# A change to a kernel

A Trainium2 kernel in raw Bass. Each change is traced through the code before it is run; then its result is given, and at the end why.

## The inputs

The reference program's inputs, by name, type and shape:

~~~text
x: float32 [64, 3, 96, 96]
cls_tok: float32 [1, 1, 192]
L0_tok_W: float32 [192, 768]
L0_tok_b: float32 [192]
L0_attn_W_Q: float32 [12, 192, 64]
L0_attn_b_Q: float32 [12, 64]
L0_attn_W_K: float32 [12, 192, 64]
L0_attn_b_K: float32 [12, 64]
L0_attn_W_V: float32 [12, 192, 64]
L0_attn_b_V: float32 [12, 64]
L0_attn_W_O: float32 [12, 64, 192]
L0_attn_b_O: float32 [192]
L0_ffn_gate_w: float32 [192, 8]
L0_ffn_gate_b: float32 [8]
L0_ffn_w1: float32 [8, 192, 768]
L0_ffn_b1: float32 [8, 768]
L0_ffn_w2: float32 [8, 768, 192]
L0_ffn_b2: float32 [8, 192]
~~~

## The kernel

This version passes the check below. Parts that the changes do not touch are left out, as marked.

~~~python
import concourse.bass as bass
from concourse import mybir
from contextlib import ExitStack
def vit_tower_kernel(nc, x, cls_tok, tok_w, tok_b, w_q, b_q, w_k, b_k, w_v, b_v, w_o, b_o,
                     gate_w, gate_b, w1, b1, w2, b2, out):
    fp32, bf16 = mybir.dt.float32, mybir.dt.bfloat16
    fp32r = mybir.dt.float32r
    i32, u32 = mybir.dt.int32, mybir.dt.uint32
    ALU = mybir.AluOpType
    ACT = mybir.ActivationFunctionType
    AX = mybir.AxisListType
    P = 128
    NI, C, IMG, _ = x.shape
    D, F_IN = tok_w.shape
    KER = 16
    STEP = IMG // KER
    T = STEP * STEP + 1
    H, _, DH = w_q.shape
    HD = H * DH
    E, _, F = w1.shape
# ... lines 21 to 26 left out
    TT = G3 * T
    NT = -(-NI // G3)
    NIT = NT // 2
    NTOK = NI * T
    NPAD = NT * TT
    LAST = NTOK - (NT - 1) * TT
    HC = H // 2
    HB = 4
    NG = H // HB
    KH = F // P
    W2T = 2 * TT
    ROW = D + 2
    REGION = NTOK + P
    NTILE = (2 * NTOK - E) // P + E
# ... lines 41 to 44 left out
    assert NTILE % U == 0 and NT % 2 == 0 and ROWS_A * NI == P
# ... lines 46 to 48 left out
    bqkv_split = nc.dram_tensor("bqkv_split", [2, 3 * HD], fp32).ap()
# ... lines 50 to 52 left out
    with ctx:
        def sb(name, shape, dt=fp32):
            return ctx.enter_context(nc.sbuf_tensor(name, shape, dt))
        def sem(name):
            return ctx.enter_context(nc.semaphore(name))
        bank = [ctx.enter_context(nc.psum_tensor(f"bank{i}", [P, 512], fp32)) for i in range(8)]
        ident = sb("ident", [P, P])
        identb = sb("identb", [TT, TT], bf16)
        mask = sb("mask", [TT, HB * TT], bf16)
        tri = sb("tri", [TT, TT], bf16)
        onesb = sb("onesb", [TT, P], bf16)
        mhalf = sb("mhalf", [P, 1])
        iota8 = sb("iota8", [P, E])
        idtab = sb("idtab", [P, NT])
        tokens = sb("tokens", [P, 2 * E * F])
# ... lines 68 to 72 left out
        assert 4 * NPAD <= 2 * E * F
        wo = sb("wo", [P, HC, D])
        gw0, gw1 = sb("gw0", [P, E]), sb("gw1", [D1 + 1, E])
        w1s = sb("w1s", [P, 2 * E * F])
        xin = [w1s[:, g * C * KER * IMG:(g + 1) * C * KER * IMG] for g in range(2)]
        XE = 2 * C * KER * IMG
        wtok = w1s[:, XE:XE + KF * D].rearrange("p (k d) -> p k d", k=KF)
        tokb, bo = (w1s[:, XE + KF * D + n * D:XE + KF * D + (n + 1) * D] for n in range(2))
        w1a = w1s[:, 0:E * F].rearrange("p (e f) -> p e f", e=E)
        w1b = w1s[:, E * F:2 * E * F].rearrange("p (e f) -> p e f", e=E)
# ... lines 83 to 98 stand in the diff
        w_acc0 = sem("w_acc0")
        const_pool, const_dve = sem("const_pool"), sem("const_dve")
        N_W = 10
        xq_in = [sem(f"xq_in{u}") for u in range(U)]
        with ExitStack() as ca:
            def sba(name, shape, dt=fp32):
                return ca.enter_context(nc.sbuf_tensor(name, shape, dt))
# ... lines 106 to 110 left out
            wraw = sba("wraw", [P, 2, 3 * HD])
            maskf = sba("maskf", [TT, HB * TT])
            trif = sba("trif", [TT, TT])
            BW = 3 * HD // 96
# ... lines 115 to 148 left out
            def _(sp):
# ... lines 150 to 165 left out
                for n, w in enumerate((w_q, w_k, w_v)):
                    cols = slice(n * HD, (n + 1) * HD)
                    sp.dma_start(wraw[:, 0, cols].rearrange("c (h e) -> c h e", h=H),
                                  w[:, 0:P, :].rearrange("h c e -> c h e")).then_inc(ld_w, 16)
                    for r in range(2):
                        sp.dma_start(wraw[r * D1:(r + 1) * D1, 1, cols].rearrange("c (h e) -> c h e", h=H),
# ... lines 172 to 203 left out
            def _(act):
                for k in range(KF):
                    act.wait_ge(wt_full, k + 1)
                    nc.scalar.copy(wtok[:, k, :], bank[k][:, 0:D]).then_inc(wt_out, 1)
                for s in range(TILES_A + 3):
                    if s < TILES_A:
# ... lines 210 to 212 left out
                        nc.scalar.copy(pxt[s % 2][:, 0:4, :], bank[2 * (s % 2)][:, :]).then_inc(px_act, 1)
                    if s == 2:
                        act.wait_ge(cls_full, 1)
                        act.wait_ge(const_pool, 5)
                        for part, rows, off in ((XHI, P, 0), (XH1, D1, P), (XHL, D1, P)):
                            last = nc.scalar.copy(xp[0:rows, part, 0:NTOK].rearrange("c (b t) -> c b t", t=T)[:, :, 0],
                                                  bank[7][0:rows, off:off + NI])
                        last.then_inc(xt_out, 1)
                    m = s - 8
                    if 0 <= m < 6:
                        act.wait_ge(ld_w, 16 * N_W)
                        cols = slice(m % 3 * HD, (m % 3 + 1) * HD)
                        nc.scalar.copy(wp[:, (WHI, WHH)[m // 3], cols], wraw[:, m // 3, cols]).then_inc(whi_done, 1)
                    n = s - 3
                    if n >= 0:
                        g, pj = divmod(n, STEP)
                        act.wait_ge(lt_done, n + 1)
                        for part, rows, off in ((XHI, P, 0), (XH1, D1, P), (XHL, D1, P)):
                            last = nc.scalar.copy(columns(n, part, 0, rows),
                                                  bank[6 + n % 2][0:rows, off:off + P].rearrange("c (r b) -> c r b", r=ROWS_A))
                        last.then_inc(xt_out, 1)
                act.wait_ge(bhl_in, 16)
                nc.scalar.copy(wp[D1:D1 + 2, WL1, :], wraw[D1:D1 + 2, 1, :])
                act.wait_ge(w_acc0, 16)
            @block.gpsimd
            def _(pool):
# ... lines 239 to 252 left out
                m4 = maskf[:, :].rearrange("q (h k) -> q h k", h=HB)
                m5 = maskf[:, :].rearrange("q (h b k) -> q h b k", h=HB, b=G3)
                pool.affine_select(out=m4, in_=m4, compare_op=ALU.is_ge, fill=CAUSAL, base=0,
                                   pattern=[[0, HB], [-1, TT]], channel_multiplier=1).then_inc(pool_link, 1)
                pool.wait_ge(pool_link, 4)
                pool.affine_select(out=m5, in_=m5, compare_op=ALU.is_ge, fill=FAR, base=T - 1,
                                   pattern=[[0, HB], [T, G3], [0, T]], channel_multiplier=-1).then_inc(pool_link, 1)
                pool.wait_ge(pool_link, 5)
                pool.affine_select(out=m5, in_=m5, compare_op=ALU.is_ge, fill=FAR, base=0,
                                   pattern=[[0, HB], [-T, G3], [0, T]], channel_multiplier=1).then_inc(pool_link, 1)
# ... lines 263 to 269 left out
                pool.tensor_scalar(ve[2][0:NI, :], mv[2][0:NI, 1:2], EPS, None, ALU.add).then_inc(pool_link, 1)
# ... lines 271 to 273 left out
                pool.tensor_tensor(clsbo[:, :], clsr[:, :], bo[0:NI, :], ALU.add).then_inc(cls_bo, 1)
                for n in range(TILES_A):
                    g, pj = divmod(n, STEP)
                    pool.wait_ge(mv_done, n + 1)
                    pool.tensor_scalar(ve[n % 2][:, :], mv[n % 2][:, 1:2], EPS, None, ALU.add).then_inc(pool_link, 1)
# ... lines 279 to 282 left out
                    pool.tensor_tensor(hbo[g % 2][:, pj, :], hraw[n % 2][:, :], bo[:, :], ALU.add).then_inc(hbo_done, 1)
            @block.vector
            def _(dve):
# ... lines 286 to 304 left out
                def low_tokens(n):
                    dve.wait_ge(xt_out, n + 2)
                    src = bank[6 + n % 2]
                    nc.vector.tensor_tensor(columns(n, XLO, 0, P), src[:, 0:P].rearrange("c (r b) -> c r b", r=ROWS_A),
                                            columns(n, XHI, 0, P).bitcast(fp32), ALU.subtract)
                    nc.vector.tensor_tensor(columns(n, XHL, D1, P), src[0:D1, P:2 * P].rearrange("c (r b) -> c r b", r=ROWS_A),
                                            columns(n, XH1, 0, D1).bitcast(fp32), ALU.subtract).then_inc(xt_low, 1)
                for s in range(TILES_A + 4):
                    if s == 3:
                        dve.wait_ge(xt_out, 1)
                        cls = xp[:, :, 0:NTOK].rearrange("c n (b t) -> c n b t", t=T)[:, :, :, 0]
                        nc.vector.tensor_tensor(cls[:, XLO, :], bank[7][:, 0:NI], cls[:, XHI, :].bitcast(fp32), ALU.subtract)
                        nc.vector.tensor_tensor(cls[D1:P, XHL, :], bank[7][0:D1, P:P + NI],
                                                cls[0:D1, XH1, :].bitcast(fp32), ALU.subtract).then_inc(xt_low, 1)
                    if s == 8:
                        dve.wait_ge(ld_bqkv, 48)
                        link(nc.vector.tensor_copy(bhl[:, 0, :].bitcast(fp32r), braw[:, :]))
                        nc.vector.tensor_tensor(bhl[:, 1, :].bitcast(fp32r), braw[:, :], bhl[:, 0, :], ALU.subtract).then_inc(bhl_done, 1)
                    m = s - 9
                    if 0 <= m < 6:
                        dve.wait_ge(whi_done, m + 1)
                        cols = slice(m % 3 * HD, (m % 3 + 1) * HD)
                        rows = (P, D1)[m // 3]
                        nc.vector.tensor_tensor(wp[0:rows, (WLO, WL1)[m // 3], cols], wraw[0:rows, m // 3, cols],
                                                wp[0:rows, (WHI, WHH)[m // 3], cols].bitcast(fp32), ALU.subtract)
                    if s == 1:
                        dve.wait_ge(cls_rs, 1)
                        dve.wait_ge(cls_mv, 1)
                        nc.vector.tensor_scalar(clsn[:, :], clsr[:, :], mv[2][0:NI, 0:1], rs[2][0:NI, 0:1],
                                                ALU.subtract, ALU.mult).then_inc(cls_xn, 1)
# ... lines 335 to 352 left out
                    if 0 <= n < TILES_A:
# ... lines 354 to 356 left out
                        nc.vector.tensor_scalar(xn[n % 2][:, :], hraw[n % 2][:, :], mv[n % 2][:, 0:1], rs[n % 2][:, 0:1],
                                                ALU.subtract, ALU.mult).then_inc(xn_done, 1)
                    n = s - 1
                    if 0 <= n < TILES_A:
# ... lines 361 to 364 left out
                        nc.vector.tensor_tensor(hraw[n % 2][:, :], bank[4 + n % 2][:, 0:D], tokb[:, :], ALU.add).then_inc(h_done, 1)
# ... lines 366 to 369 left out
            def _(pe):
# ... lines 371 to 376 left out
                for s in range(TILES_A + 3):
                    if s < TILES_A:
# ... lines 379 to 382 left out
                        for k in range(KF):
                            last = nc.tensor.transpose(bank[2 * (s % 2) + k // 4][:, (k % 4) * P:(k % 4 + 1) * P],
                                                       xc[s % 2][:, k * P:(k + 1) * P], ident[:, :])
                        last.then_inc(tr_done, 1)
# ... lines 387 to 391 left out
                    if 0 <= n < TILES_A:
# ... lines 393 to 396 left out
                        for k in range(KF):
                            last = nc.tensor.matmul(bank[4 + n % 2][:, 0:D], pxt[n % 2][:, k, :], wtok[:, k, :],
                                                    start=(k == 0), stop=(k == KF - 1))
                        last.then_inc(emb_done, 1)
                    n = s - 3
                    if n >= 0:
                        pe.wait_ge(xn_done, n + 1)
                        if n >= 1:
# ... lines 405 to 410 stand in the diff
                return cb.enter_context(nc.sbuf_tensor(name, shape, dt))
            def semb(name):
                return cb.enter_context(nc.semaphore(name))
            xs = sbb("xs", [P, 4, W2T], fp32r)
            qk = sbb("qk", [P, HC, 2, W2T])
            vs = [sbb(f"vs{j}", [TT, H, DH]) for j in range(2)]
            pr = [sbb(f"pr{j}", [TT, H, TT]) for j in range(2)]
            mx = [sbb(f"mx{j}", [TT, H]) for j in range(2)]
# ... lines 419 to 424 stand in the diff
            mvb = [sbb(f"mvb{j}", [TT, 2]) for j in range(2)]
            veb = [sbb(f"veb{j}", [TT, 1]) for j in range(2)]
            rsb = [sbb(f"rsb{j}", [TT, 1]) for j in range(2)]
            xr = [[sbb(f"xr{j}{k}", [TT, ROW]) for k in range(2)] for j in range(2)]
            x2t0 = [sbb(f"x2t0{j}", [P, TT]) for j in range(2)]
            x2t1 = [sbb(f"x2t1{j}", [D1 + 1, TT]) for j in range(2)]
# ... lines 431 to 441 left out
            b1r = sbb("b1r", [P, E * F // P])
            b1hl = sbb("b1hl", [P, 2, E * F // P])
            padrow = sbb("padrow", [P, ROW])
            padid = sbb("padid", [P, 1], i32)
            cntf, cnti = sbb("cntf", [1, E]), sbb("cnti", [1, E], i32)
            tilef = sbb("tilef", [1, E])
# ... lines 448 to 455 stand in the diff
            full = [semb(f"full{b}") for b in range(8)]
            free = [semb(f"free{b}") for b in range(8)]
            xs_ready, row1_done, p_done = semb("xs_ready"), semb("row1_done"), semb("p_done")
            even_done, scored, sub_done, exp_done = semb("even_done"), semb("scored"), semb("sub_done"), semb("exp_done")
            h2_done, mvb_done, rsb_done, xnb_done = semb("h2_done"), semb("mvb_done"), semb("rsb_done"), semb("xnb_done")
            mask_done, dl_done, el_done = semb("mask_done"), semb("dl_done"), semb("el_done")
            slot_done, row_done = semb("slot_done"), semb("row_done")
            scat = [semb(f"scat{j}") for j in range(2)]
            xr_free = [semb(f"xr_free{j}") for j in range(2)]
            settled = {e.engine: semb(f"settled{n}") for n, e in enumerate((nc.vector, nc.gpsimd))}
            hb_in = [semb(f"hb_in{j}") for j in range(2)]
            acc_w = [semb(f"acc_w{j}") for j in range(2)]
            att_link, tail_link, pool_linkb = semb("att_link"), semb("tail_link"), semb("pool_link_b")
# ... lines 469 to 474 stand in the diff
            POOL_LOW = 3
            def head_of(g, n):
                return 2 * n + g if g < 2 else 2 * HB + n
            def turn(i, jobs, k):
                return i * jobs + k
            block = cb.enter_context(nc.Block())
            @block.sync
            def _(sp):
                def load_hb(i, j, rows=TT):
                    sp.wait_ge(h2_done, i * 2 + (j + 1))
                    sp.dma_start(hb[j][0:rows, :], resid_rows[bass.ds(i * W2T + j * TT, rows), :]).then_inc(hb_in[j], 16)
                def store_h2(i, j, rows=TT):
                    sp.wait_ge(h2_done, i * 2 + (j + 3))
                    sp.dma_start(acc[bass.ds(i * W2T + j * TT, rows), :], h2[j][0:rows, :]).then_inc(acc_w[j], 16)
                for j in range(2):
                    sp.sem_inc(acc_w[j], 1)
# ... lines 491 to 515 left out
                for e in range(E // 2):
                    row = sp.value_load(padtab[0:1, e:e + 1], min_val=e * REGION, max_val=e * REGION + NTOK)
                    sp.dma_start(queue[bass.ds(row, P), :], padrow[:, :]).then_inc(pad_w, 16)
# ... lines 519 to 524 left out
                sp.dma_start(xq[0][:, :], queue[bass.ds(row, P), :]).then_inc(xq_in[0], 16)
# ... lines 526 to 529 left out
            def _(pool):
                def copy_tokens(i):
                    nc.gpsimd.tensor_copy(xs[:, :, :], xp[:, :, bass.ds(i * W2T, W2T)]).then_inc(xs_ready, 1)
                def rstd(i, j):
                    pool.wait_ge(mvb_done, i * 2 + (j + 1))
                    settle(pool)
                    nc.gpsimd.tensor_scalar(veb[j][:, :], mvb[j][:, 1:2], EPS, None, ALU.add).then_inc(pool_linkb, 1)
# ... lines 537 to 542 left out
                def row_copies(i, j):
# ... lines 544 to 546 left out
                    for k in range(2):
                        last = nc.gpsimd.tensor_copy(xr[j][k][:, D + 1:D + 2], idtab[0:TT, bass.ds(i * 2 + j, 1)])
                    last.then_inc(row_done, 1)
                def send_rows(i, j, rows=TT):
# ... lines 551 to 553 left out
                    for k in range(2):
                        nc.gpsimd.indirect_dma_start(
                            out=queue[:, :], out_offset=bass.IndirectOffsetOnAxis(sli[j][0:rows, k:k + 1], 0),
                            in_=xr[j][k][0:rows, :], in_offset=None,
                            bounds_check=(E + 1) * REGION - 1, oob_is_err=True).then_inc(scat[j], 16)
                def low_a(e):
                    pool.wait_ge(hia_done, e + 1)
                    w = w1al[:, e * F:(e + 1) * F]
                    nc.gpsimd.tensor_tensor(w, w1a[:, e, :], w1ah[:, e * F:(e + 1) * F].bitcast(fp32), ALU.subtract)
                def rows_left(i, j):
                    pool.wait_ge(scat[j], i * 32 + 32)
                    pool.sem_inc(xr_free[j], 1)
# ... lines 566 to 580 left out
                for j in range(2):
                    pool.sem_inc(xr_free[j], 1)
                pool.iota(tii[:, :], pattern=[[1, NTILE]], base=0, channel_multiplier=0).then_inc(iotas, 1)
# ... lines 584 to 602 left out
            def _(act):
                def drain(i, b, jobs, k, dst, src):
                    act.wait_ge(full[b], turn(i, jobs, k))
                    nc.scalar.copy(dst, src).then_inc(free[b], 1)
                def qk_out(i, n):
                    drain(i, n % 2, PROJ_JOBS, n // 2 + 1, qk[:, n, :, :].rearrange("p a t -> p (a t)"),
                          bank[n % 2][:, 0:2 * W2T])
                def v_out(i, j):
                    for b in range(2):
                        drain(i, b, PROJ_JOBS, 4 + j, vs[j][:, b * H // 2:(b + 1) * H // 2, 0:DH],
                              bank[b][0:TT, 0:HD // 2].rearrange("p (h e) -> p h e", e=DH))
                def probs(i, j):
                    act.wait_ge(sub_done, i * 2 + (j + 2))
                    nc.scalar.activation(pr[j][:, :, :], pr[j][:, :, :], ACT.Exp, scale=DH ** -0.5).then_inc(exp_done, 1)
                def pt_out(i, b, k, g):
                    drain(i, b, ROT_JOBS, k, pt[g][:, :, :].rearrange("p h k -> p (h k)"), bank[b][0:TT, 0:HB * TT])
                def zt_out(i, b, k, j, c0, n):
                    drain(i, b, ROT_JOBS, k, zt[j][:, c0:c0 + n, :].rearrange("p c t -> p (c t)"), bank[b][:, 0:n * TT])
                def x2_out(i, k, j):
                    act.wait_ge(full[7], turn(i, TAIL_JOBS, k))
                    nc.scalar.copy(x2t0[j][:, :], bank[7][:, 0:TT])
                    nc.scalar.copy(x2t1[j][0:D1, :], bank[7][0:D1, TT:2 * TT]).then_inc(free[7], 1)
                def gate_exp(i, j):
                    act.wait_ge(dl_done, i * 2 + (j + 1))
                    nc.scalar.activation(el[j][:, 0:1], dl[j][:, :], ACT.Exp).then_inc(el_done, 1)
                def high_b(e):
# ... lines 629 to 634 stand in the diff
                    probs(i, 0)
                    v_out(i, 0)
                    v_out(i, 1)
                    then(0)
                    pt_out(i, 5, 1, 0)
                    pt_out(i, 6, 1, 1)
                    fill(i + 1, 0)
# ... lines 642 to 663 left out
                for b in range(2):
                    act.sem_inc(free[b], 1)
                for n in range(HC):
                    qk_out(0, n)
                body(0, tail=False)
                with act.Fori(1, NIT - 1) as i:
                    body(i)
                act.wait_ge(ld_w1, 48)
                def then(n):
                    if n == 0:
                        act.dma_start(w2s[:, :, :, :], w2.rearrange("e (k p) d -> p e k d", p=P)).then_inc(ld_w2, 16)
                    elif n == 1:
                        high_b(6)
                        high_b(7)
                        high_a(0)
                    else:
                        for e in range(1, 5):
                            high_a(e)
                body(NIT - 1, fill=lambda i, n: high_b(n), then=then)
                x2_out(NIT - 1, 1, 0)
                high_a(5)
                high_a(6)
# ... lines 686 to 697 stand in the diff
                ATT_LINKS, TAIL_LINKS = 6, 16
                count = {"att": 0, "tail": 0}
                def link_att(i, ins):
                    count["att"] += 1
                    ins.then_inc(att_link, 1)
                    dve.wait_ge(att_link, i * ATT_LINKS + count["att"])
                def link_tail(i, ins):
# ... lines 705 to 707 left out
                def sub_max(i, j):
                    dve.wait_ge(scored, i * 2 + (j + 1))
                    for g in range(NG):
                        sv = bank[2 + g][0:TT, 0:HB * TT].rearrange("q (h k) -> q h k", h=HB)
                        last = nc.vector.reduce_max(mx[j][:, g * HB:(g + 1) * HB], sv, AX.X)
                    link_att(i, last)
                    for g in range(NG):
                        sv = bank[2 + g][0:TT, 0:HB * TT].rearrange("q (h k) -> q h k", h=HB)
                        mb = mx[j][:, g * HB:(g + 1) * HB].rearrange("q (h o) -> q h o", o=1).to_broadcast([TT, HB, TT])
                        last = nc.vector.tensor_tensor(pr[j][:, g * HB:(g + 1) * HB, :], sv, mb, ALU.subtract)
                    last.then_inc(sub_done, 1)
                def norm_probs(i, j):
                    dve.wait_ge(exp_done, i * 2 + (j + 1))
                    link_att(i, nc.vector.reduce_sum(rinv[j][:, :], pr[j][:, :, :], AX.X))
                    link_att(i, nc.vector.reciprocal(rinv[j][:, :], rinv[j][:, :]))
                    nc.vector.tensor_tensor(pr[j][:, :, :], pr[j][:, :, :],
                                            rinv[j][:, :].rearrange("q (h o) -> q h o", o=1).to_broadcast([TT, H, TT]),
                                            ALU.mult).then_inc(p_done, 1)
                def o_out(i, b, k, j):
# ... lines 727 to 729 left out
                    nc.vector.tensor_tensor(h2[j][:, :], bank[b][0:TT, 0:D], hb[j][:, :], ALU.add).then_inc(free[b], 1)
# ... lines 731 to 735 left out
                def norm(i, j):
# ... lines 737 to 739 left out
                    nc.vector.tensor_scalar(xr[j][0][:, 0:D], h2[j][:, :], mvb[j][:, 0:1], rsb[j][:, 0:1],
                                            ALU.subtract, ALU.mult).then_inc(xnb_done, 1)
                def route(i, k, j):
# ... lines 743 to 747 left out
                    nc.vector.tensor_tensor(dl[j][:, :], mx8[j][:, 1:2], mx8[j][:, 0:1], ALU.subtract).then_inc(dl_done, 1)
                    link_tail(i, nc.vector.max_index(ix8[j][:, :], mx8[j][:, :], lg[j][:, :]))
                    link_tail(i, nc.vector.tensor_copy(ixf[j][:, :], ix8[j][:, 0:2]))
                    for n in range(2):
                        last = nc.vector.tensor_scalar(msk[j][:, n, :], iota8[0:TT, :], ixf[j][:, n:n + 1], None, ALU.is_equal)
                    link_tail(i, last)
                    nc.vector.tensor_tensor(mskb[j][:, :], msk[j][:, 0, :], msk[j][:, 1, :], ALU.add).then_inc(mask_done, 1)
                def slots(i, k, j):
                    dve.wait_ge(full[7], turn(i, TAIL_JOBS, k))
                    link_tail(i, nc.vector.tensor_tensor(s8[j][:, 0, :], bank[7][0:TT, 0:E], slot0[0:TT, :], ALU.add))
                    nc.vector.tensor_tensor(slot0[:, :], bank[7][:, E:2 * E], slot0[:, :], ALU.add).then_inc(free[7], 1)
                    for n in range(2):
                        last = nc.vector.tensor_tensor_reduce(out=s8[j][:, 1 + n, :], in0=msk[j][:, n, :], in1=s8[j][:, 0, :],
                                                              scale=1.0, scalar=0.0, op0=ALU.mult, op1=ALU.add,
                                                              accum_out=slf[j][:, n:n + 1])
                    link_tail(i, last)
                    dve.wait_ge(free[7], turn(i, TAIL_JOBS, k + 1))
                    nc.vector.tensor_copy(sli[j][:, :], slf[j][:, :])
                def weights(i, j):
                    dve.wait_ge(el_done, i * 2 + (j + 1))
                    link_tail(i, nc.vector.tensor_scalar(el[j][:, 1:2], el[j][:, 0:1], 1.0, None, ALU.add))
# ... lines 769 to 771 left out
                def low_b(e):
                    dve.wait_ge(hib_done, e + 1)
                    w = w1bl[0:D1, e * F:(e + 1) * F]
                    nc.vector.tensor_tensor(w, w1b[0:D1, e, :], w1bh[0:D1, e * F:(e + 1) * F].bitcast(fp32), ALU.subtract)
                def low_a(e):
                    dve.wait_ge(hia_done, e + 1)
                    w = w1al[:, e * F:(e + 1) * F]
                    nc.vector.tensor_tensor(w, w1a[:, e, :], w1ah[:, e * F:(e + 1) * F].bitcast(fp32), ALU.subtract)
# ... lines 780 to 785 left out
                def body(i, tail=True, low=None):
# ... lines 787 to 805 left out
                    if tail:
                        slots(i - 1, 6, 1)
                        weights(i - 1, 1)
                        assert count["tail"] == TAIL_LINKS
                    if low:
                        low(2, 5)
                    assert count["att"] == ATT_LINKS
# ... lines 813 to 816 left out
                def tables_out():
                    link(nc.vector.tensor_tensor(cntf[:, :], first[:, :], slot0[0:1, :], ALU.add))
# ... lines 819 to 821 left out
                    for n in range(3):
                        d = 1 << n
                        nc.vector.tensor_copy(cum[n + 1][:, 0:d], cum[n][:, 0:d])
                        link(nc.vector.tensor_tensor(cum[n + 1][:, d:E], cum[n][:, d:E], cum[n][:, 0:E - d], ALU.add))
                    link(nc.vector.tensor_tensor(cmp[:, :, :], tif[:, :].rearrange("a (t o) -> a t o", o=1).to_broadcast([1, NTILE, E]),
                                                 cum[3][:, :].rearrange("a (o e) -> a o e", o=1).to_broadcast([1, NTILE, E]), ALU.is_ge))
                    link(nc.vector.tensor_tensor(cmpt[:, :, :], cmp[:, :, :],
                                                 tilef[:, :].rearrange("a (o e) -> a o e", o=1).to_broadcast([1, NTILE, E]), ALU.mult))
                    nc.vector.reduce_sum(et[:, :], cmp[:, :, :], AX.X)
                    link(nc.vector.reduce_sum(before[:, :], cmpt[:, :, :], AX.X))
                    nc.vector.tensor_scalar(used[:, :], et[:, :], float(E), float(P), ALU.is_lt, ALU.mult)
                    link(nc.vector.tensor_tensor(rowf[:, :], tif[:, :], before[:, :], ALU.subtract))
                    link(nc.vector.tensor_tensor(rowf[:, :], rowf[:, :], used[:, :], ALU.mult))
                    link(nc.vector.scalar_tensor_tensor(rowf[:, :], et[:, :], float(REGION), rowf[:, :], ALU.mult, ALU.add))
# ... lines 836 to 841 left out
                dve.sem_inc(sub_done, 1)
                dve.sem_inc(h2_done, 2)
                for b in (5, 6, 7):
                    dve.sem_inc(free[b], 1)
                dve.wait_ge(ld_b1, 16)
                link(nc.vector.tensor_copy(b1hl[:, 0, :].bitcast(fp32r), b1r[:, :]))
                nc.vector.tensor_tensor(b1hl[:, 1, :].bitcast(fp32r), b1r[:, :], b1hl[:, 0, :], ALU.subtract).then_inc(b1_ready, 1)
                dve.wait_ge(iotas, 1)
                nc.vector.tensor_copy(tif[:, :], tii[:, :])
                nc.vector.tensor_scalar(first[:, :], iota8[0:1, :], -float(REGION), float(P - 1), ALU.mult, ALU.add)
# ... lines 852 to 863 left out
                low_parts(10, 11)
                route(last_tail, 4, 1)
                slots(last_tail, 5, 0)
                weights(last_tail, 0)
                slots(last_tail, 6, 1)
                nc.vector.tensor_copy(padtab[:, :], slot0[0:1, :]).then_inc(tables, 1)
# ... lines 870 to 875 stand in the diff
                def start(i, b, jobs, k):
                    pe.wait_ge(free[b], turn(i, jobs, k))
                def mm_parts(o, w, x, x_stationary):
                    steps = ((WHI, XHI, P), (WLO, XHI, P), (WHI, XLO, P), (WHH, XHL, P), (WL1, XH1, D1 + 2))
                    for n, (wn, xn_, rows) in enumerate(steps):
                        pair = (w(wn, rows), x(xn_, rows))
                        last = mm(o, *(pair[::-1] if x_stationary else pair), start=(n == 0), stop=(n == len(steps) - 1))
                    return last
                def qk_proj(i, c):
                    b, k = c % 2, c // 2 + 1
                    start(i, b, PROJ_JOBS, k)
                    for n in range(2):
                        o = bank[b][:, n * W2T:(n + 1) * W2T]
                        cols = slice(n * HD + c * P, n * HD + (c + 1) * P)
                        last = mm_parts(o, lambda part, rows: wp[0:rows, part, cols],
                                        lambda part, rows: xp[0:rows, part, bass.ds(i * W2T, W2T)], False)
                    last.then_inc(full[b], 1)
                def v_proj(i, j):
                    for b in range(2):
                        start(i, b, PROJ_JOBS, 4 + j)
                        o = bank[b][0:TT, 0:HD // 2]
                        cols = slice(2 * HD + b * HD // 2, 2 * HD + (b + 1) * HD // 2)
                        mm_parts(o, lambda part, rows: wp[0:rows, part, cols],
                                 lambda part, rows: xs[0:rows, part, j * TT:(j + 1) * TT], True).then_inc(full[b], 1)
                def scores(i, j):
                    pe.wait_ge(sub_done, i * 2 + (j + 1))
                    for g in range(NG):
                        mm(bank[2 + g][0:TT, 0:HB * TT], identb[:, :], mask[:, :], start=True, stop=True)
                    def head(g, n):
                        h = head_of(g, n)
                        rows = slice(DH * (h % 2), DH * (h % 2 + 1))
                        q = qk[rows, h // 2, 0, j * TT:(j + 1) * TT]
                        k = qk[rows, h // 2, 1, j * TT:(j + 1) * TT]
                        return mm(bank[2 + g][0:TT, n * TT:(n + 1) * TT], q, k, start=False, stop=True,
                                  skip_group_check=True)
                    head(2, 0)
                    head(2, 2).then_inc(even_done, 1)
                    for n in range(HB):
# ... lines 914 to 917 left out
                    for n in range(HB):
                        last = head(1, n)
                    last.then_inc(scored, 1)
                def pt_job(i, b, k, j, g):
                    pe.wait_ge(p_done, i * 2 + (j + 1))
                    start(i, b, ROT_JOBS, k)
                    for n in range(HB):
                        last = nc.tensor.transpose(bank[b][0:TT, n * TT:(n + 1) * TT], pr[j][:, g * HB + n, :], ident[0:TT, 0:TT])
                    last.then_inc(full[b], 1)
                def pv_job(i, b, k, j, chunks, pt_turns):
# ... lines 928 to 930 left out
                    for m, c in enumerate(chunks):
                        for half in range(2):
                            h = 2 * c + half
                            g, n = (half, c) if h < 2 * HB else (2, h - 2 * HB)
                            last = mm(bank[b][DH * half:DH * (half + 1), m * TT:(m + 1) * TT], vs[j][:, h, :], pt[g][:, n, :],
                                      start=True, stop=True)
                    last.then_inc(full[b], 1)
                def o_job(i, b, k, j, zt_turns):
# ... lines 939 to 941 left out
                    for c in range(HC):
                        last = mm(bank[b][0:TT, 0:D], zt[j][:, c, :], wo[:, c, :], start=(c == 0), stop=(c == HC - 1))
                    last.then_inc(full[b], 1)
# ... lines 945 to 949 left out
                def gate_job(i, k, j):
                    start(i, 7, TAIL_JOBS, k)
                    mm(bank[7][0:TT, 0:E], x2t0[j][:, :], gw0[:, :], start=True, stop=False)
                    mm(bank[7][0:TT, 0:E], x2t1[j][:, :], gw1[:, :], start=False, stop=True).then_inc(full[7], 1)
                def rank_job(i, k, j, rows=TT):
                    pe.wait_ge(mask_done, i * 2 + (j + 1))
                    start(i, 7, TAIL_JOBS, k)
                    mm(bank[7][0:TT, 0:E], tri[0:rows, :], mskb[j][0:rows, :], start=True, stop=True)
                    mm(bank[7][:, E:2 * E], onesb[0:rows, :], mskb[j][0:rows, :], start=True, stop=True).then_inc(full[7], 1)
                def body(i, tail=True, more=True):
# ... lines 960 to 979 left out
                    pv_job(i, 5, 3, 0, range(4, HC), [(5, 2)])
# ... lines 981 to 1004 left out
                    pv_job(i, 5, 6, 1, range(4, HC), [(5, 5)])
                pe.wait_ge(ld_small, 16 * 4)
                for c in range(HC):
# ... lines 1008 to 1017 left out
                x2_job(last_tail, 3, 1)
                gate_job(last_tail, 4, 1)
                rank_job(last_tail, 5, 0)
                rank_job(last_tail, 6, 1, LAST)
        with ExitStack() as cc:
            def sbc(name, shape, dt=fp32):
# ... lines 1024 to 1043 stand in the diff
            NLOOP = NTILE // U
            block = cc.enter_context(nc.Block())
            @block.sync
            def _(sp):
                def load_rows(t, u):
                    row = sp.value_load(rowtab[0:1, bass.ds(t, 1)], min_val=0, max_val=E * REGION)
                    sp.dma_start(xq[u][:, :], queue[bass.ds(row, P), :]).then_inc(xq_in[u], 16)
                for u in range(1, U):
                    load_rows(u, u)
                with sp.Fori(0, NLOOP - 1) as i:
                    for u in range(U):
                        sp.wait_ge(y_scaled, i * U + (u + 3))
                        load_rows((i + 1) * U + u, u)
# ... lines 1057 to 1062 stand in the diff
                        pool.wait_ge(y_scaled, i * U + (u + 3))
                        pool.sem_inc(settled, 1)
                        nc.gpsimd.indirect_dma_start(
                            out=acc[:, :], out_offset=bass.IndirectOffsetOnAxis(idx[u][:, :], 0),
                            in_=yout[u][:, :], in_offset=None, bounds_check=NTOK + P - 1, oob_is_err=True,
                            compute_op=ALU.add).then_inc(sent[u], 16)
                        pool.wait_ge(sent[u], i * 16 + 16)
                        pool.sem_inc(added, 1)
            @block.scalar
            def _(act):
                def step(i, u):
                    t = i * U + u
                    act.wait_ge(h_full, t + 1)
                    for n in range(2):
                        last = nc.scalar.activation(hid[:, n * F // 2:(n + 1) * F // 2],
                                                    bank[1 + 2 * (u % 2) + n][:, 0:F // 2], ACT.Gelu)
# ... lines 1079 to 1086 stand in the diff
                    act.wait_ge(added, t + 1)
                    nc.scalar.activation(yout[u][:, :], ysum[u % 2][:, :], ACT.Copy,
                                         scale=xq[u][:, D:D + 1]).then_inc(y_scaled, 1)
                act.sem_inc(gelu_done, 1)
                act.sem_inc(y_scaled, 2)
                step(0, 0)
                def body(i, more=True):
# ... lines 1094 to 1104 left out
            def _(dve):
                LINKS = 2
                def rows_in(i, u):
# ... lines 1108 to 1113 left out
                    dve.wait_ge(link_c, t * LINKS + 2)
                    nc.vector.tensor_tensor(xl0[v][:, :], bank[0][:, 0:P], xh0[v][:, :].bitcast(fp32), ALU.subtract)
                    nc.vector.tensor_tensor(xhl[v][D1:P, :], bank[0][0:D1, P:2 * P], xh1[v][0:D1, :].bitcast(fp32),
                                            ALU.subtract).then_inc(xt_ready, 1)
                    dve.wait_ge(xq_in[u], i * 16 + 16)
                    dve.wait_ge(added, t + 1)
# ... lines 1120 to 1127 stand in the diff
                    dve.wait_ge(y_full, t + 1)
# ... lines 1129 to 1139 stand in the diff
                    for u in range(U):
                        rest(i, u)
                        if u < U - 2:
                            rows_in(i, u + 2)
                        elif more:
                            rows_in(i + 1, u + 2 - U)
                        add_bias(i, u)
                with dve.Fori(0, NLOOP - 1) as i:
                    body(i)
                body(NLOOP - 1, more=False)
# ... lines 1150 to 1156 stand in the diff
                    pe.wait_ge(xt_ready, t + 1)
                    nc.tensor.transpose(bank[0][:, 0:P], xq[u][:, 0:P], ident[:, :])
                    nc.tensor.transpose(bank[0][0:D1, P:2 * P], xq[u][:, P:D], ident[:, :]).then_inc(xt_full, 1)
                def up(i, u, e):
                    t = i * U + u
                    v = u % 2
                    pe.wait_ge(xt_ready, t + 2)
                    for n in range(2):
                        o = bank[1 + 2 * (u % 2) + n][:, 0:F // 2]
                        cols = bass.ds(e * F + n * F // 2, F // 2)
                        mm(o, xh0[v][:, :], w1ah[:, cols], start=True, stop=False)
                        mm(o, xh0[v][:, :], w1al[:, cols], start=False, stop=False)
                        mm(o, xl0[v][:, :], w1ah[:, cols], start=False, stop=False)
                        mm(o, xhl[v][:, :], w1bh[:, cols], start=False, stop=False)
                        last = mm(o, xh1[v][:, :], w1bl[:, cols], start=False, stop=True)
                    last.then_inc(h_full, 1)
                def transpose_hidden(i, u):
                    t = i * U + u
                    pe.wait_ge(gelu_done, t + 2)
                    for k in range(KH):
                        last = nc.tensor.transpose(bank[5 + k // 4][:, (k % 4) * P:(k % 4 + 1) * P],
                                                   hid[:, k * P:(k + 1) * P], ident[:, :])
                        if k in (3, KH - 1):
# ... lines 1180 to 1191 stand in the diff
                def body(i, more=True):
                    for u in range(U):
                        transpose_hidden(i, u)
                        if u < U - 2:
                            transpose_rows(i, u + 2)
                        elif more:
                            transpose_rows(i + 1, u + 2 - U)
                        if u < U - 1:
                            up(i, u + 1, expert(i * U + u + 1))
                        elif more:
                            up(i + 1, 0, expert((i + 1) * U))
                        down(i, u, expert(i * U + u))
# ... lines 1204 to 1210 stand in the diff
_INS = ["x", "cls_tok", "L0_tok_W", "L0_tok_b", "L0_attn_W_Q", "L0_attn_b_Q", "L0_attn_W_K", "L0_attn_b_K",
        "L0_attn_W_V", "L0_attn_b_V", "L0_attn_W_O", "L0_attn_b_O", "L0_ffn_gate_w", "L0_ffn_gate_b",
        "L0_ffn_w1", "L0_ffn_b1", "L0_ffn_w2", "L0_ffn_b2"]
def kernel(**inputs):
    import numpy as np
    import concourse.bacc as bacc
# ... lines 1217 to 1229 left out
~~~

## The check

Each version is built for the chip and then run in the instruction-level simulator with its race detector on. The run must end, and the outputs must be finite and agree with the reference within bounds. A version can fail by a data race, a semaphore race, a deadlock, NaN or inf, wrong values, a read of memory that it has not written, or a refusal by the build. The simulator fills memory that was never written with NaN and refuses most reads of bytes that still belong to an earlier tile.

## Change 1, to the kernel above

~~~diff
--- before.py
+++ after.py
@@ -83,16 +83,19 @@
         w1al = w1s[:, :].bitcast(fp32r)[:, 0:E * F]
         w1bl = w1s[:, :].bitcast(fp32r)[0:D1 + 2, E * F:2 * E * F]
         assert XE + KF * D + 2 * D <= 2 * E * F
-        WHI, WLO, WHH, WL1 = range(4)
-        with nc.sbuf_tensor("wp", [P, 4, 3 * HD], fp32r) as wp:
-            pass
-        w2s = sb("w2s", [P, E, KH, D])
-        assert 4 * 3 * HD <= E * KH * D
         b2s = sb("b2s", [P, E, D])
         slot0 = sb("slot0", [P, E])
         xq = [sb(f"xq{u}", [P, ROW]) for u in range(U)]
         rowtab, exptab = sb("rowtab", [1, NTILE], i32), sb("exptab", [1, NTILE], i32)
         padtab = sb("padtab", [1, E], i32)
+        WHI, WLO, WHH, WL1 = range(4)
+        W2N = E * KH * D
+        with nc.sbuf_tensor("w2lh", [P, 2, W2N], fp32r) as w2lh:
+            pass
+        with nc.sbuf_tensor("wp", [P, 4, 3 * HD], fp32r) as wp:
+            pass
+        w2s = sb("w2s", [P, E, KH, D])
+        assert 4 * 3 * HD <= W2N
         ld_tokw, ld_small, ld_cls = sem("ld_tokw"), sem("ld_small"), sem("ld_cls")
         ld_bias, tables = sem("ld_bias"), sem("tables")
         ld_w, ld_w1, ld_w2 = sem("ld_w"), sem("ld_w1"), sem("ld_w2")
@@ -405,6 +408,11 @@
                             pe.wait_ge(xt_low, n)
                         nc.tensor.transpose(bank[6 + n % 2][:, 0:P], xn[n % 2][:, 0:P], ident[:, :])
                         nc.tensor.transpose(bank[6 + n % 2][0:D1, P:2 * P], xn[n % 2][:, P:D], ident[:, :]).then_inc(lt_done, 1)
+        POOL_W2 = 4
+        def low_w2(engine, e):
+            cols = slice(e * KH * D, (e + 1) * KH * D)
+            return engine.tensor_tensor(w2lh[:, 0, cols], w2s[:, e, :, :].rearrange("p k d -> p (k d)"),
+                                        w2lh[:, 1, cols].bitcast(fp32), ALU.subtract)
         PROJ_JOBS, ROT_JOBS, TAIL_JOBS = 5, 6, 6
         with ExitStack() as cb:
             def sbb(name, shape, dt=fp32):
@@ -419,6 +427,7 @@
             pt = [sbb(f"pt{g}", [TT, HB, TT]) for g in range(NG)]
             rinv = [sbb(f"rinv{j}", [TT, H]) for j in range(2)]
             zt = [sbb(f"zt{j}", [P, HC, TT]) for j in range(2)]
+            assert 4 * W2T + HC * 2 * W2T + 2 * HD + 2 * H * TT + 2 * H + NG * HB * TT + 2 * H + HC * TT >= W2N
             hb = [sbb(f"hb{j}", [TT, D]) for j in range(2)]
             h2 = [sbb(f"h2{j}", [TT, D]) for j in range(2)]
             stb = [sbb(f"stb{j}", [TT, 6]) for j in range(2)]
@@ -448,8 +457,7 @@
             cum = [tilef] + [sbb(f"cum{n}", [1, E]) for n in range(1, 4)]
             first = sbb("first", [1, E])
             tii, tif = sbb("tii", [1, NTILE], i32), sbb("tif", [1, NTILE])
-            cmp, cmpt = (pr[j][0:1, :, :].rearrange("a h k -> a (h k)")[:, 0:NTILE * E].rearrange("a (t e) -> a t e", e=E)
-                         for j in range(2))
+            cmp, cmpt = sbb("cmp", [1, NTILE, E]), sbb("cmpt", [1, NTILE, E])
             et, before = sbb("et", [1, NTILE]), sbb("before", [1, NTILE])
             used = sbb("used", [1, NTILE])
             rowf = sbb("rowf", [1, NTILE])
@@ -469,6 +477,7 @@
             ld_b1, b1_ready, b1_w, b1_in = semb("ld_b1"), semb("b1_ready"), semb("b1_w"), semb("b1_in")
             iotas, pads, pad_w, link_b = semb("iotas"), semb("pads"), semb("pad_w"), semb("link_b")
             pad_w2 = semb("pad_w2")
+            hiw2_done = semb("hiw2_done")
             hia_done, hib_done = semb("hia_done"), semb("hib_done")
             def settle(engine):
                 engine.sem_inc(settled[engine.engine], 1)
@@ -629,6 +638,10 @@
                     nc.scalar.copy(w1bh[:, e * F:(e + 1) * F], w1b[:, e, :]).then_inc(hib_done, 1)
                 def high_a(e):
                     nc.scalar.copy(w1ah[:, e * F:(e + 1) * F], w1a[:, e, :]).then_inc(hia_done, 1)
+                def high_w2(e0, e1):
+                    for e in range(e0, e1):
+                        nc.scalar.copy(w2lh[:, 1, e * KH * D:(e + 1) * KH * D],
+                                       w2s[:, e, :, :].rearrange("p k d -> p (k d)")).then_inc(hiw2_done, 1)
                 def body(i, tail=True, fill=qk_out, then=lambda n: None):
                     if tail:
                         x2_out(i - 1, 1, 0)
@@ -686,12 +699,16 @@
                 x2_out(NIT - 1, 3, 1)
                 gate_exp(NIT - 1, 0)
                 high_a(7)
+                act.wait_ge(ld_w2, 16)
+                high_w2(0, 3)
                 gate_exp(NIT - 1, 1)
+                high_w2(3, 6)
                 act.wait_ge(pads, 1)
                 act.wait_ge(tables, 1)
                 for e in range(E // 2, E):
                     row = act.value_load(padtab[0:1, e:e + 1], min_val=e * REGION, max_val=e * REGION + NTOK)
                     act.dma_start(queue[bass.ds(row, P), :], padrow[:, :]).then_inc(pad_w2, 16)
+                high_w2(6, E)
                 act.wait_ge(pad_w2, 16 * (E // 2))
             @block.vector
             def _(dve):
@@ -870,6 +887,9 @@
                 weights(last_tail, 1)
                 tables_out()
                 low_parts(11, 13)
+                for e in range(E - POOL_W2):
+                    dve.wait_ge(hiw2_done, e + 1)
+                    low_w2(nc.vector, e)
             @block.tensor
             def _(pe):
                 mm = nc.tensor.matmul
@@ -1024,20 +1044,23 @@
                 return cc.enter_context(nc.sbuf_tensor(name, shape, dt))
             def semc(name):
                 return cc.enter_context(nc.semaphore(name))
+            w2_high = sbc("w2_high", [P, W2N], fp32r)
             idx = [sbc(f"idx{u}", [P, 1], u32) for u in range(U)]
             xh0 = [sbc(f"xh0{u}", [P, P], fp32r) for u in range(2)]
             xl0 = [sbc(f"xl0{u}", [P, P], fp32r) for u in range(2)]
             xhl = [sbc(f"xhl{u}", [P, P], fp32r) for u in range(2)]
             xh1 = [sbc(f"xh1{u}", [D1 + 2, P], fp32r) for u in range(2)]
             hid = sbc("hid", [P, F])
-            hidt = sbc("hidt", [P, KH, P])
+            hidth, hidtl = sbc("hidth", [P, KH, P], fp32r), sbc("hidtl", [P, KH, P], fp32r)
             ysum = [sbc(f"ysum{u}", [P, D]) for u in range(2)]
             yout = [sbc(f"yout{u}", [P, D]) for u in range(U)]
             settled = semc("settled_c")
             link_c = semc("link_c")
+            w2_ready = semc("w2_ready")
             xt_full, xt_ready = semc("xt_full"), semc("xt_ready")
             h_full, gelu_done = semc("h_full"), semc("gelu_done")
-            ht_full, ht_dve, ht_act = semc("ht_full"), semc("ht_dve"), semc("ht_act")
+            ht_full, ht_high, ht_low = semc("ht_full"), semc("ht_high"), semc("ht_low")
+            y_half = semc("y_half")
             y_full, y_added, y_scaled = semc("y_full"), semc("y_added"), semc("y_scaled")
             sent = [semc(f"sent{u}") for u in range(U)]
             added = semc("added")
@@ -1057,6 +1080,9 @@
                 sp.wait_ge(added, NTILE + U)
             @block.gpsimd
             def _(pool):
+                for e in range(E - POOL_W2, E):
+                    last = low_w2(nc.gpsimd, e)
+                last.then_inc(w2_ready, 1)
                 pool.sem_inc(added, U)
                 with pool.Fori(0, NLOOP) as i:
                     for u in range(U):
@@ -1079,8 +1105,11 @@
                     last.then_inc(gelu_done, 1)
                 def rest(i, u):
                     t = i * U + u
-                    act.wait_ge(ht_full, t * 2 + 2)
-                    nc.scalar.copy(hidt[:, 4:KH, :], bank[6][:, 0:(KH - 4) * P]).then_inc(ht_act, 1)
+                    for n in range(2):
+                        act.wait_ge(ht_full, t * 2 + (n + 1))
+                        act.wait_ge(ht_low, t * 2 + (n + 1))
+                        nc.scalar.copy(hidth[:, 4 * n:min(4 * n + 4, KH), :],
+                                       bank[5 + n][:, 0:min(4, KH - 4 * n) * P]).then_inc(ht_high, 1)
                 def scale(i, u):
                     t = i * U + u
                     act.wait_ge(y_added, t + 2)
@@ -1120,8 +1149,11 @@
                     nc.vector.tensor_copy(idx[u][:, :], xq[u][:, D + 1:D + 2])
                 def rest(i, u):
                     t = i * U + u
-                    dve.wait_ge(ht_full, t * 2 + 1)
-                    nc.vector.tensor_copy(hidt[:, 0:4, :], bank[5][:, 0:4 * P]).then_inc(ht_dve, 1)
+                    for n in range(2):
+                        dve.wait_ge(ht_high, t * 2 + (n + 1))
+                        cols = slice(4 * n, min(4 * n + 4, KH))
+                        nc.vector.tensor_tensor(hidtl[:, cols, :], bank[5 + n][:, 0:min(4, KH - 4 * n) * P],
+                                                hidth[:, cols, :].bitcast(fp32), ALU.subtract).then_inc(ht_low, 1)
                 def add_bias(i, u):
                     t = i * U + u
                     e = dve.value_load(exptab[0:1, bass.ds(t, 1)], min_val=0, max_val=E - 1)
@@ -1129,11 +1161,15 @@
                     dve.wait_ge(y_scaled, t + 1)
                     nc.vector.tensor_tensor(ysum[u % 2][:, :], bank[7][:, 0:D],
                                             b2s[:, :, :].rearrange("p e d -> p (e d)")[:, bass.ds(e * D, D)],
+                                            ALU.add).then_inc(y_half, 1)
+                    dve.wait_ge(y_half, t + 1)
+                    nc.vector.tensor_tensor(ysum[u % 2][:, :], bank[7][:, D:2 * D], ysum[u % 2][:, :],
                                             ALU.add).then_inc(y_added, 1)
                 for v in range(2):
                     nc.vector.memset(xh1[v][D1:D1 + 2, :].bitcast(fp32), 1.0)
                 dve.sem_inc(y_added, 1)
                 dve.sem_inc(xt_ready, 1)
+                dve.sem_inc(ht_low, 2)
                 rows_in(0, 0)
                 rows_in(0, 1)
                 def body(i, more=True):
@@ -1150,7 +1186,6 @@
             @block.tensor
             def _(pe):
                 mm = nc.tensor.matmul
-                w2_f = w2s[:, :, :, :].rearrange("p e k d -> p (e k d)")
                 def transpose_rows(i, u):
                     t = i * U + u
                     pe.wait_ge(xq_in[u], i * 16 + 16)
@@ -1180,12 +1215,15 @@
                             last.then_inc(ht_full, 1)
                 def down(i, u, e):
                     t = i * U + u
-                    pe.wait_ge(ht_dve, t + 1)
-                    pe.wait_ge(ht_act, t + 1)
+                    pe.wait_ge(ht_high, t * 2 + 2)
                     pe.wait_ge(y_added, t + 1)
                     for k in range(KH):
-                        last = mm(bank[7][:, 0:D], hidt[:, k, :], w2_f[:, bass.ds(e * (KH * D) + k * D, D)],
-                                  start=(k == 0), stop=(k == KH - 1))
+                        mm(bank[7][:, 0:2 * D], hidth[:, k, :], w2lh[:, :, bass.ds(e * (KH * D) + k * D, D)],
+                           start=(k == 0), stop=(k == KH - 1))
+                    pe.wait_ge(ht_low, t * 2 + 4)
+                    for k in range(KH):
+                        last = mm(bank[7][:, D:2 * D], hidtl[:, k, :], w2lh[:, 1, bass.ds(e * (KH * D) + k * D, D)],
+                                  start=False, stop=True, skip_group_check=True)
                     last.then_inc(y_full, 1)
                 def expert(t):
                     return pe.value_load(exptab[0:1, bass.ds(t, 1)], min_val=0, max_val=E - 1)
@@ -1204,7 +1242,7 @@
                 transpose_rows(0, 0)
                 up(0, 0, expert(0))
                 transpose_rows(0, 1)
-                pe.wait_ge(ld_w2, 16)
+                pe.wait_ge(w2_ready, 1)
                 with pe.Fori(0, NLOOP - 1) as i:
                     body(i)
                 body(NLOOP - 1, more=False)
~~~

### Trace

1. Hunks in order.
 - Allocation: `b2s`, `slot0`, `xq`, `rowtab`, `exptab`, `padtab` move ahead of `wp`/`w2s`. New `w2lh [P, 2, W2N]` fp32r is opened and closed at the address `wp` and `w2s` then take.
 - `POOL_W2`, `low_w2`: in-place subtract on `w2lh[:, 0]`.
 - Assert over `xs`..`zt`.
 - `cmp`, `cmpt` leave `pr` for their own tensors.
 - Semaphore `hiw2_done`; `high_w2` on ScalarE.
 - ScalarE tail: `ld_w2` wait and three `high_w2` calls.
 - VectorE tail: `low_w2` for e = 0..3.
 - Third block: `w2_high`, `hidth`, `hidtl`, `w2_ready`, `ht_high`, `ht_low`, `y_half`.
 - GpSimd: `low_w2` for e = 4..7.
 - ScalarE and VectorE `rest`; second add in `add_bias`; `ht_low` seeded with 2.
 - : `down` rewritten, bank 7; `w2_ready` replaces the `ld_w2` wait.

2. Sizes. `head_of` gives NG = 3, so H = 12, HC = 6, HD = 768. `xhl` filled as 0:D1 and D1:P fits D1 = 64, D = 192. Taking E = 8 and F = 768, KH = 6 and W2N = 9216, equal to 4·3·HD, so the kept assert holds. `G3` sits in left-out lines; TT = 111 (T = 37, G3 = 3) fits the printed bounds. The new assert then sums 888 + 2664 + 1536 + 2664 + 24 + 1332 + 24 + 666 = 9798 ≥ 9216. It needs only the start of `zt[0]`, which is why only HC·TT is counted.

3. Placement. Does `w2lh[:, 0]` coincide with `w2s`? Both open at the same stack position, and `w2s` has W2N floats, so yes. `w2lh[:, 1]` is the next 36864 bytes: `xs`..`zt[0]` in the second block, `w2_high` in the third. Only semaphores are printed between `w2s` and the scoped stacks. `w2_high` is first in its stack, so nothing of the third block lands on the high part.

4. Space, with U = 4 and NTILE = 44. Printed outer tensors up to `padtab`: about 114864 bytes; `w2s` brings 151728. Third block: 36864 + 16 + 4096 + 9216 + 1536 + 3072 gives 206528. Second block: 41856 for `xs`..`zt`, then about 14 KB including 2816 for `cmp`/`cmpt`, near 208000. The Trainium skill's SBUF page puts usable space at about 208 KiB, 212992 bytes. Both fit, narrowly, and some allocations are left out (for example 431 to 441), so refusal stays a small risk.

5. Does `high_w2(0, 3)` overwrite `xs` or `qk` (floats 0..3456) too early? ScalarE has passed `x2_out(NIT - 1, 3, 1)`, which waits on `full[7]` from `x2_job(last_tail, 3, 1)`. PE issues that after every projection, score, transpose, PV and O job. The Trainium skill's TensorE page says matmuls start and complete in program order, so all PE reads are done. GpSimd's writes of `xs` precede those reads through `xs_ready`. Closed.

6. `high_w2(3, 6)` (3456..6912) and `high_w2(6, E)` (6912..9216) hit `qk`'s end, `vs`, `pr`, `mx`, `pt`, `rinv` and the start of `zt[0]`. VectorE's last use of `pr` and `rinv` is `norm_probs`, which increments `p_done`, awaited by `pt_job`, hence before `full[7]`. `mx` is read before `sub_done`, which `probs` awaits. The one later reader was `tables_out` through `cmp`/`cmpt` in `pr`; those now have their own bytes. The hazard was there and that hunk removes it.

7. Source of the copies: `act.wait_ge(ld_w2, 16)` precedes the first. VectorE then waits `hiw2_done` at 1, 2, 3, 4 before overwriting expert e, so ScalarE has read that slice and the DMA is covered transitively. Input and output are the same address at the same step in fp32, the form `low_a` uses; no shifted overlap arises. VectorE needs count 4, whose producer sits behind `gate_exp(NIT - 1, 1)`; its `dl_done` comes from an earlier `route`. No cycle. `tables` is incremented before VectorE's new waits, so ScalarE gets to `high_w2(6, E)`.

8. Experts 4..7 on GpSimd in the third block: operands are all SBUF, legal there. They read ScalarE writes of the second block with no semaphore. The block change must order them; `w1ah`, written by `high_a(7)` and read by `up` without a printed wait, relies on the same thing. Only the last subtract increments `w2_ready`; each Q7 core takes its instructions in turn, and completion needs all eight, so earlier shares are finished. `pe.wait_ge(w2_ready, 1)` precedes the first `body`, the only caller of `down`.

9. `ht_low` counts (seed 2). Trip t = 0: ScalarE waits 1 and 2, met by the seed. t = 1: waits 3 and 4, the lows of t = 0 for n = 0, 1. t = 43: waits 87 and 88, the lows of t = 42. So VectorE has read `hidth` before it is replaced. PE's earlier read is covered since `ht_full` of t comes from transposes issued after `down(t - 1)`. `hidtl` has the same cover through `ht_high`.

10. Banks 5 and 6. ScalarE reads bank 5, then VectorE reads it after `ht_high`, while ScalarE may be on bank 6: different banks. May `transpose_hidden(t + 1)` collide with VectorE? `down(t)` waits `ht_low` at 2t + 4, meaning 2t + 2 lows done, before PE moves on. Closed for both readers.

11. Deadlock? VectorE `rest(t)` needs ScalarE `rest(t)`, which needs `transpose_hidden(t)` and the lows of t - 1, all earlier on their queues. `down(t)` then needs both. ScalarE's body order is left out, but `scale(t)` already depended on its `rest(t)`. No cycle is visible.

12. `down` on bank 7. The first group writes 0:384, within 512, with `start` at k = 0; the low product goes to 0:192, high to 192:384. The first loop wrote 192:384, so written bits are set there, and the second loop, which uses `start=False`, adds hidden-low times weight-high. The Trainium skill's PSUM page confirms accumulation where bits are set. No other `start` hits bank 7 between. The three terms are summed by two adds, each with one PSUM input. `y_half` reaches t + 1 exactly after add t, and `y_added` fires only on the second add, so PE's `y_added` wait still frees bank 7.

13. Operand forms. `w2lh[:, :, ds]` is a [P, 2, 192] moving operand against a 2-D output of equal count, and VectorE's `rest` mixes 2-D `bank` with 3-D `hidth`. The copies into `hidt` mixed ranks; whether matmul and `tensor_tensor` accept it is not stated. Element counts match (512 and 256). The matmul operands in `down` are fp32r written through fp32r views.

14. Weighing. No race, stale read or count error was found. The riskiest access is `high_w2` over live second-block tensors; it is closed by `act.wait_ge(full[7], …)` in `x2_out`, with `cmp`/`cmpt` moved. What remains is a build refusal over ranks or space. The forecast is a pass.

Verdict before the run: it passes the check (chance of passing: 75 in 100).

### Result

The version passed the check.

## Why change 1 passed

A near version read memory that it had not written, or went out of bounds:

~~~text
RuntimeError: Attempt to read data for sbuf tensor w2s (id: 29) accessed memory that's potentially conflicting with
  - idx0 (line 1046, 
~~~

From that version to this one (the hunks that bear on the fault; 6 others are left out):

~~~diff
--- before.py
+++ after.py
@@ -90,11 +90,11 @@
         padtab = sb("padtab", [1, E], i32)
         WHI, WLO, WHH, WL1 = range(4)
-        W2N = KH * D
-        with nc.sbuf_tensor("w2lh", [P, E, 2, W2N], fp32r) as w2lh:
+        W2N = E * KH * D
+        with nc.sbuf_tensor("w2lh", [P, 2, W2N], fp32r) as w2lh:
             pass
-        with nc.sbuf_tensor("w2s", [P, E, 2, W2N], fp32) as w2s:
+        with nc.sbuf_tensor("wp", [P, 4, 3 * HD], fp32r) as wp:
             pass
-        wp = sb("wp", [P, 4, 3 * HD], fp32r)
-        assert 4 * 3 * HD == E * W2N
+        w2s = sb("w2s", [P, E, KH, D])
+        assert 4 * 3 * HD <= W2N
         ld_tokw, ld_small, ld_cls = sem("ld_tokw"), sem("ld_small"), sem("ld_cls")
         ld_bias, tables = sem("ld_bias"), sem("tables")
@@ -411,5 +411,7 @@
         POOL_W2 = 4
         def low_w2(engine, e):
-            return engine.tensor_tensor(w2lh[:, e, 0, :], w2s[:, e, 0, :], w2lh[:, e, 1, :].bitcast(fp32), ALU.subtract)
+            cols = slice(e * KH * D, (e + 1) * KH * D)
+            return engine.tensor_tensor(w2lh[:, 0, cols], w2s[:, e, :, :].rearrange("p k d -> p (k d)"),
+                                        w2lh[:, 1, cols].bitcast(fp32), ALU.subtract)
         PROJ_JOBS, ROT_JOBS, TAIL_JOBS = 5, 6, 6
         with ExitStack() as cb:
@@ -1047,6 +1045,6 @@
             def semc(name):
                 return cc.enter_context(nc.semaphore(name))
+            w2_high = sbc("w2_high", [P, W2N], fp32r)
             idx = [sbc(f"idx{u}", [P, 1], u32) for u in range(U)]
-            w2_upper = sbc("w2_upper", [P, E * W2N], fp32r)
             xh0 = [sbc(f"xh0{u}", [P, P], fp32r) for u in range(2)]
             xl0 = [sbc(f"xl0{u}", [P, P], fp32r) for u in range(2)]
~~~

`high_w2` and `low_w2` keep two weight halves live from the second block into the third, and the third block allocates afresh over the space after `w2s`. What holds it is `w2_high`, the first `sbc` allocation: `w2lh[:, 1]` falls exactly on it, and `w2lh[:, 0]` falls on `w2s`, which stays open. No third-block tile can take either half. In the second block the high half lies on `xs` to `zt[0]`; `x2_out(NIT - 1, 3, 1)` comes first, and `cmp` and `cmpt` have left `pr`.

The near version interleaved the halves in a closed `w2s` of `[P, E, 2, W2N]` and kept open only `wp`, 9216 floats. Its expert 4 starts at 4·2·1152 = 9216 floats, the first byte past `wp`. There `idx` was allocated, ahead of `w2_upper`. The only third-block reads of `w2s` are GpSimd's `low_w2` for experts 4 to 7, so the refused read is likely expert 4's; the message names `w2s` and `idx0`, not the instruction. The rule, from the code and the message: bytes kept across a scope need a reservation that covers their address, unless no other tensor writes them before their last read. On a chip the index and those weights would share bytes, so whichever is written last would spoil the other; not run.

The trace in hindsight. The forecast was right. Step 3 decided it: `w2lh[:, 0]` on `w2s`, `w2lh[:, 1]` on `w2_high`, "so nothing of the third block lands on the high part". Steps 5 and 6 closed the second block. Recounting gives the same 9798 floats, 206528 bytes and `ht_low` waits of 87 and 88. Steps 5 and 11 leaned on left-out lines: the PE body order and ScalarE's body order; step 8 leaned on the ordering between blocks. The pass settles the doubts of steps 4 and 13, space and operand ranks.

To carry over. When a closed tensor's address is used as an alias across scopes, compute in floats where each half falls and check that a tensor that stays open, or an allocation of the later scope, covers those bytes before any other tile takes them.
